# A change to a kernel

A Trainium2 kernel in raw Bass. Each change is traced through the code before it is run; then its result is given, and at the end why.

## The inputs

From the reference program:

~~~python
kernel_name = 'mk_sandwich_d1_jaxref_r4_4a7449'
_drawn_inputs = setup_inputs
def setup_inputs(seed: int=0):
    np.random.seed(seed)
    _w = jnp.asarray
    def _L0_attn_setup():
        import jax, jax.numpy as jnp
        import numpy as np
        import math
        HIDDEN = 512
        NUM_HEADS = 16
        HEAD_SIZE = HIDDEN // NUM_HEADS
        BATCH = 2
        SEQ = 512
        key = jax.random.key(seed)
        k_x, k_wq, k_bq, k_wo, k_bo = jax.random.split(key, 5)
        scale_in = 1.0 / math.sqrt(HIDDEN)
        return {'x': jax.random.normal(k_x, (BATCH, SEQ, HIDDEN), dtype=jnp.float32), 'Wqkv': jax.random.normal(k_wq, (HIDDEN, 3 * HIDDEN), dtype=jnp.float32) * scale_in, 'bqkv': jax.random.normal(k_bq, (3 * HIDDEN,), dtype=jnp.float32) * 0.01, 'Wo': jax.random.normal(k_wo, (HIDDEN, HIDDEN), dtype=jnp.float32) * scale_in, 'bo': jax.random.normal(k_bo, (HIDDEN,), dtype=jnp.float32) * 0.01}
    _L0_attn_in = _L0_attn_setup()
    def _L0_ffn_setup():
        import jax, jax.numpy as jnp
        import numpy as np
        ZERO_POINT = 128.0
        def _dequant(wq, scale):
            return (wq.astype(jnp.float32) - ZERO_POINT) * scale[:, None]
        key = jax.random.key(seed)
        ks = jax.random.split(key, 7)
        H, I = (512, 2048)
        B, S = (2, 512)
        hidden_state = jax.random.normal(ks[0], (B, S, H), dtype=jnp.float32)
        gate_w = jax.random.randint(ks[1], (I, H), 0, 64, dtype=jnp.int32)
        up_w = jax.random.randint(ks[2], (I, H), 0, 64, dtype=jnp.int32)
        down_w = jax.random.randint(ks[3], (H, I), 0, 64, dtype=jnp.int32)
        gate_scale = jax.random.uniform(ks[4], (I,), dtype=jnp.float32) * 0.02
        up_scale = jax.random.uniform(ks[5], (I,), dtype=jnp.float32) * 0.02
        down_scale = jax.random.uniform(ks[6], (H,), dtype=jnp.float32) * 0.02
        return {'hidden_state': hidden_state, 'gate_w': gate_w, 'gate_scale': gate_scale, 'up_w': up_w, 'up_scale': up_scale, 'down_w': down_w, 'down_scale': down_scale}
    _L0_ffn_in = _L0_ffn_setup()
    _d = {'L0_attn_x': _L0_attn_in['x'], 'L0_attn_Wqkv': _L0_attn_in['Wqkv'], 'L0_attn_bqkv': _L0_attn_in['bqkv'], 'L0_attn_Wo': _L0_attn_in['Wo'], 'L0_attn_bo': _L0_attn_in['bo'], 'L0_ffn_gate_w': _L0_ffn_in['gate_w'], 'L0_ffn_gate_scale': _L0_ffn_in['gate_scale'], 'L0_ffn_up_w': _L0_ffn_in['up_w'], 'L0_ffn_up_scale': _L0_ffn_in['up_scale'], 'L0_ffn_down_w': _L0_ffn_in['down_w'], 'L0_ffn_down_scale': _L0_ffn_in['down_scale']}
    _x0 = _d['L0_attn_x']
    _d['L0_attn_x'] = jax.random.normal(jax.random.fold_in(jax.random.key(seed), 1), (4, 1024, 512), dtype=_x0.dtype)
    del _x0
    return _d
def setup_inputs(seed=0):
    import zlib
    import numpy as np
    out = dict(_drawn_inputs(seed))
    spreads = {}
    factors = {}
    for name, (base, spread) in spreads.items():
        noise = np.random.default_rng([zlib.crc32(name.encode()), seed]).standard_normal(out[name].shape)
        drawn = base * np.exp(spread * noise) if base else spread * noise
        out[name] = jnp.asarray(drawn.astype(out[name].dtype))
    for name, factor in factors.items():
        out[name] = (out[name] * factor).astype(out[name].dtype)
    return out
~~~

## The kernel

This version passes the check below. Parts that the changes do not touch are left out, as marked.

~~~python
from contextlib import ExitStack
import concourse.bass as bass
from concourse import mybir
from concourse.alu_op_type import AluOpType as ALU
F32 = mybir.dt.float32
F32R = mybir.dt.float32r
F16 = mybir.dt.float16
BF16 = mybir.dt.bfloat16
I32 = mybir.dt.int32
ACT = mybir.ActivationFunctionType
AX = mybir.AxisListType
B, S, D = 4, 1024, 512
NH, HD = 16, 32
I = 2048
EPS = 1e-5
NG = 4 * B
NT = B * S // 128
XS = 1024.0
T = 4096.0
MROW = 32768.0
HBOUND = (128.0 * D) ** 2
HMAX = 60000.0
TERMS = ((0, 0), (1, 0), (0, 1))
STEPS = [(j, kb) for j in range(2) for kb in range(4 * j + 3)]
NS = len(STEPS)
def blocks(j, kb):
    d = max(0, kb - 4 * j)
    return [(kb, d * 128, d * 128)] + ([(kb + 1, 128, 384)] if d == 2 else [])
def begin(j, kb):
    return blocks(j, kb)[-1][1]
def last(j, kb):
    return kb == 4 * j + 2
FFN = [(w, c) for c in range(4) for w in range(4)] + [(4, c) for c in range(8)]
def staged(kinds, items):
    n = len(kinds)
    return [[(kinds[s], items[i - s]) for s in reversed(range(n)) if 0 <= i - s < len(items)]
            for i in range(len(items) + n - 1)]
LOTS = [[(2, 0, 384, 0)], [(1, 0, 256, 0), (0, 0, 128, 256)], [(3, 0, 512, 0)], [(6, 512, 384, 0)],
        [(5, 512, 256, 0), (4, 512, 128, 256)], [(4, 0, 512, 0)], [(5, 0, 512, 0)], [(6, 0, 512, 0)],
        [(7, 0, 512, 0)], [(7, 512, 512, 0)]]
EARLY = 2
def diagonal(qb, k0, w):
    return k0 + w == (qb + 1) * 128
LN1 = ("ln1_stats", "ln1_norm", "ln1_turn")
LN2 = ("wo_stats", "wo_z", "residual", "norm2", "turn2")
DEV_FOR = {"ln1_norm": "ln1_stats", "wo_z": "wo_stats", "norm2": "residual"}
def with_dev(job):
    return [("dev", DEV_FOR[job[0]], job[1]), job] if job[0] in DEV_FOR else [job]
def projections(n):
    b, g = divmod(n, 4)
    out = {}
    if n + 2 < NG:
        for i, s in enumerate(((1, 3, 7, 9), (0, 1, 2, 3), (1, 3, 7, 9), (1, 3, 5, 8))[g]):
            out[s] = ("qk", n + 2, i % 2, i // 2)
    if n == 0:
        for i, s in enumerate((0, 2, 5, 8)):
            out[s] = ("vproj", 4 + i)
    if b + 1 < B:
        first = 8 * b + 8 + (0, 0, 2, 6)[g]
        for i, s in enumerate(((), (7, 9), (0, 2, 5, 8), (0, 2))[g]):
            out[s] = ("vproj", first + i)
    if g == 3:
        for i, s in enumerate((5, 7, 9) if n == NG - 1 else (7, 9)):
            out[s] = ("woproj", 8 * b + i)
    elif b > 0 and g < 2:
        for i, s in enumerate(((0, 2, 5, 8), (5, 8))[g]):
            out[s] = ("woproj", 8 * b - 8 + (2, 6)[g] + i)
    return out
def row_work():
    room = {}
    for n in range(NG):
        for s, (j, kb) in enumerate(STEPS):
            room[NS * n + s] = 18 - (24 if s in (0, 3) else 10 if s == NS - EARLY else 0)
        for s, job in projections(n).items():
            room[NS * n + s] += 19 if job[0] == "qk" else 12
    cost = {"ln1_stats": 9, "ln1_turn": 7, "wo_stats": 9, "residual": 17, "turn2": 7}
    chains = []
    for n in range(NG):
        b, g = divmod(n, 4)
        chains += [(NS * n + s + 1, LN2, job[1]) for s, job in projections(n).items() if job[0] == "woproj"]
        if g == 1 and b + 1 < B:
            chains += [(NS * n + (0, 1, 2, 3, 4, 5, 6, 7)[k], LN1, 8 * b + 8 + k) for k in range(8)]
    at = {}
    untaken = 0
    chains.sort(key=lambda c: (c[1] is LN2, c[0]))
    left = [[first, list(kinds), t] for first, kinds, t in chains]
    for step in range(NS * NG + 24):
        for chain in left:
            ready, kinds, t = chain
            if ready > step or not kinds:
                continue
            kind = kinds[0]
            if kind == "wo_z" and ("wo_z", t - 2) in at and at.get(("norm2", t - 2), step) >= step:
                continue
            if kind == "ln1_stats" and t >= 10 and at.get(("ln1_norm", t - 2), step) + 2 > step:
                continue
            if kind in ("ln1_norm", "norm2") and untaken == 2 or kind in cost and room.get(step, 99) < cost[kind]:
                continue
            untaken += {"ln1_norm": 1, "norm2": 1, "ln1_turn": -1, "turn2": -1}.get(kind, 0)
            if kind in cost and step in room:
                room[step] -= cost[kind]
            at[kind, t] = step
            chain[0] = step + 1
            kinds.pop(0)
    return at
def order_of_jobs():
    plan = []
    add = plan.append
# ... lines 109 to 135 left out
    rows = {}
    for job, step in row_work().items():
        rows.setdefault(step, []).append(job)
    pend = None
    for n in range(NG):
# ... lines 141 to 146 left out
            add(("load_x2", 0))
        ends = projections(n)
        for s, (j, kb) in enumerate(STEPS):
            lot, of = (s + EARLY, n + 1) if s < NS - EARLY else (s + EARLY - NS, n + 2)
            if of < NG:
                add(("mjob", of, lot))
            if pend is not None:
                plan += [("den",) + pend, ("num",) + pend]
            plan += [("score", n, j, kb, h) for h in range(4)]
            if pend is not None and last(*pend[1:]):
                plan += [("invert",) + pend[:2], ("normalise",) + pend[:2]]
            if s == NS - EARLY and n + 1 < NG:
                plan += [("mjoin", n + 1), ("mturn", n + 1)]
            here = rows.get(NS * n + s, [])
            plan += [job for job in here if job[0] in ("ln1_turn", "turn2")]
            for job in here:
                if job[0] not in ("ln1_turn", "turn2"):
                    plan += with_dev(job)
            if n >= NG - 2:
                plan += [("ffn_load", i) for i in range(24) if ffn_step(i) == NS * (n - NG + 2) + s]
            if s in ends:
# ... lines 168 to 171 left out
    plan += [("den",) + pend, ("num",) + pend, ("invert",) + pend[:2], ("normalise",) + pend[:2]]
    tail = [with_dev(job) for s in range(12) for job in rows.get(NS * NG + s, [])]
    started = max(job[1] for job in plan if job[0] == "woproj") + 1
    for lot in staged(("woproj",) + LN2, list(range(started, NT))):
        tail.append([each for job in lot for each in with_dev(job)])
    plan += [("load_x2", 1), ("load_x1", 0), ("load_x1", 1), ("load_ds",)]
    later = []
    for n in range(130):
# ... lines 180 to 194 left out
def ffn_step(i):
    return 4 + i * (2 * NS - 4) // 24
PLAN = order_of_jobs()
def ordinals():
    seen, out = {}, {}
    for job in PLAN:
        seen[job[0]] = seen.get(job[0], 0) + 1
        out[job] = seen[job[0]]
    return out, seen
NO, TOTAL = ordinals()
STAT, DEV = {}, {}
for job in PLAN:
    if job[0] in ("ln1_stats", "wo_stats", "residual"):
# ... lines 208 to 213 left out
STAT_JOB = {no: job for job, no in STAT.items()}
TURN, NORMED = {}, {}
for job in PLAN:
    if job[0] in ("ln1_norm", "norm2"):
        NORMED[("ln1_turn" if job[0] == "ln1_norm" else "turn2", job[1])] = len(NORMED) + 1
    elif job[0] in ("ln1_turn", "turn2"):
        TURN[job] = len(TURN) + 1
TURN_OF = {no: TURN[job] for job, no in NORMED.items()}
BANK, FORMER, held = {}, {}, {}
turn, attention, feed = 0, False, False
def take(use, bank):
    BANK[use] = bank
    FORMER[use] = held.get(bank)
    held[bank] = use
for job in PLAN:
    kind = job[0]
# ... lines 230 to 237 left out
    elif kind in ("qk", "vproj", "woproj") and attention and not feed:
        take(job, 5)
        continue
    elif kind in ("qk", "vproj", "woproj", "score", "ln1_turn", "turn2", "norms", "mturn"):
# ... lines 242 to 247 left out
SMALL = {}
count = 0
for job in PLAN:
    if job[0] in ("norms", "qk_scale", "vo_scale"):
        count += {"norms": 2 if job[-1] != 3 else 1, "qk_scale": 2, "vo_scale": 3}[job[0]]
        SMALL[job] = count
LOT_NO = {job[1:]: NO[job] for job in PLAN if job[0] == "mjob"}
STEP = {(n, j, kb): NS * n + i + 1 for n in range(NG) for i, (j, kb) in enumerate(STEPS)}
DIAG = {step: i + 1 for i, step in enumerate(step for step in STEP if step[2] >= 4 * step[1])}
def down_value(n):
    return n + 1 + 3 * ((n + 1) // 16)
class Engine:
    def __init__(self, e):
        self.e, self.past = e, {}
    def wait_ge(self, sem, value):
        if self.past.get(sem.name, 0) < value:
            self.e.wait_ge(sem, value)
            self.past[sem.name] = value
def build(nc, x, wqkv, bqk, bqkv, wo, bo, wg, wu, gs, us, wd, ds, out):
    ctx = ExitStack()
    with ctx:
# ... lines 269 to 271 left out
            def __init__(self, at):
                self.at = at
            def __call__(self, name, shape, dt):
                n = 4 if dt in (F32, F32R, I32) else 2
                for s in shape[1:]:
                    n *= s
                t = nc.alloc_sbuf_tensor_at(name, shape, dt, offset=self.at)
                self.at += (n + 31) // 32 * 32
                assert self.at <= end, (name, self.at, end)
                return t
        ctx.enter_context(nc.sbuf_tensor("fence", [128, (end - base) // 4 - 32], F32))
        A = Map(base)
        a0 = A.at
        W = [A(f"w{p}", [128, 4, 1536], F16) for p in "hl"]
# ... lines 286 to 289 left out
        V = [V0, A("v1", [128, 8, 512], F32)]
        a2 = A.at
        packs = [[A(f"{c}pack{i}", [128, 4, S], F16) for c in "qk"] for i in range(2)]
        Pt = A("pt", [128, 2, 4, 512], F32)
        stage1 = A("stage1", [128, 2, 2, S], F16)
        stages = [stage0, stage1]
        tq = A("tq", [128, 2, 512], F32)
        a3 = A.at
        WO = [A(f"wo{p}", [128, 4, 512], F16) for p in "hl"]
        atT = [A(f"at{p}", [128, 5, S], F16) for p in "hl"]
        atf = A("atf", [128, 512], F32)
        rec = A("rec", [128, 512], F32)
        inv = A("inv", [128, 16], F32)
        raw1 = Map(A.at)("raw1", [128, 1024], I32)
        xin = A("xin", [128, 2, 512], F32)
        xn = A("xn", [128, 2, 512], F32)
        rows_at = A.at
        xr = A("xr", [128, 2, 512], F32)
        yt = A("yt", [128, 2, 512], F32)
        x1 = A("x1", [128, 2, 512], F32)
        x2s = A("x2s", [128, 2, 2, 4, 128], F16)
        grow = Map(rows_at)("grow", [128, 2, 2048], F32)
        assert A.at >= rows_at + 16384
        bo_b = A("bo_b", [128, 512], F32)
        bv_b = A("bv_b", [128, 512], F32)
        ident = A("ident", [128, 128], F32)
# ... lines 316 to 334 left out
        GU = Bm("gu", [128, 4, 2, I], F16)
        WD = Bm("wd", [128, 16, 512], F16)
        assert Bm.at <= a1
        R0 = Map(a2)
        wraw = R0("wraw", [128, 3, 4, 512], F32)
        woraw = R0("woraw", [128, 4, 512], F32)
        braw = R0("braw", [128, 1536], F32)
        R1 = Map(a1)
        sq = R1("sq", [128, 4, 2048], BF16)
        Bm = Map(a1)
        x1in = Bm("x1in", [128, 2, 4, 512], F32)
# ... lines 346 to 353 left out
        ps = ctx.enter_context(nc.psum_tensor("ps", [128, 8, 512], F32))
        NUM, DEN = ps[:, 6, :], ps[:, 7, :]
        x1d = nc.dram_tensor("x1d", (B * S, D), F32, kind="Internal").ap()
        x2d = nc.dram_tensor("x2d", (B * S // 128, 128, 1024), F16, kind="Internal").ap()
        xf = x.rearrange("b s d -> (b s) d")
        of = out.rearrange("b s d -> (b s) d")
        def sem(name):
            return ctx.enter_context(nc.semaphore(name))
        d_x, d_xr, d_p, d_m, d_o1, d_o2, d_i, d_j, d_raw = (
            [sem(f"d_{name}{k}") for k in range(2)]
            for name in ("x", "xr", "p", "m", "o1", "o2", "i", "j", "raw"))
# ... lines 365 to 367 left out
        s_const, s_bsq, s_bmax, s_sq, s_cn, s_cmax, s_pn, s_small, s_wh, s_wl, s_k1, s_us = (
            sem("s_" + name) for name in
            ("const", "bsq", "bmax", "sq", "cn", "cmax", "pn", "small", "wh", "wl", "k1", "us"))
        s_st, s_mv, s_var, s_rs, s_nb, s_xn, s_tr, s_xh, s_xl, s_x2h, s_x2l = (
            sem("s_" + name) for name in ("st", "mv", "var", "rs", "nb", "xn", "tr", "xh", "xl", "x2h", "x2l"))
        s_qk, s_qh, s_tq, s_ql, s_v, s_vw, s_mx, s_mr, s_mj, s_mt, s_mf, s_mg, s_ml = (
            sem("s_" + name) for name in
            ("qk", "qh", "tq", "ql", "v", "vw", "mx", "mr", "mj", "mt", "mf", "mg", "ml"))
        s_sc, s_ex, s_dg, s_den, s_num, s_dt, s_iv, s_rc, s_at, s_ah, s_al = (
            sem("s_" + name) for name in ("sc", "ex", "dg", "den", "num", "dt", "iv", "rc", "at", "ah", "al"))
        s_wo, s_yt, s_z, s_x1 = (sem("s_" + name) for name in ("wo", "yt", "z", "x1"))
        s_cv = [sem(f"s_cv{k}") for k in range(2)]
        s_g, s_u, s_sg, s_hf, s_hh, s_hl, s_dwn, s_ds, s_y, s_z2, s_fo = (
            sem("s_" + name) for name in ("g", "u", "sg", "hf", "hh", "hl", "dwn", "ds", "y", "z2", "fo"))
        def emptied(use):
            kind = use[0]
            if kind in ("gate", "up"):
                return {"gate": s_sg, "up": s_hf}[kind], use[1] + 1
            if kind == "max":
                return s_mr, reduced(*use[1:])
            return {"ln1_turn": s_xl, "turn2": s_x2l, "norms": s_cmax, "qk": s_tq, "vproj": s_vw,
                    "mturn": s_mf, "score": s_ex, "woproj": s_yt}[kind], NO[use]
        def used(no):
            job = STAT_JOB[no]
            if job[0] == "finish":
                return s_z2, NO[job]
            if job[0] == "wo_stats":
                return s_z, NO["wo_z", job[1]]
            return s_xn, NORMED["ln1_turn" if job[0] == "ln1_stats" else "turn2", job[1]]
        def N_(a, b):
            return nrm[:, a:b]
        c_v, c_o, esc, beta = N_(34, 35), N_(35, 36), N_(36, 37), N_(21, 22)
        def reduced(n, i, h):
            return 4 * (LOT_NO[n, i] - 1) + h + 1
        def rawof(m):
            return wraw[:, m, :, :] if m < 3 else woraw[:]
        def halves(m):
            return [w[:, :, m * 512:(m + 1) * 512] if m < 3 else w[:] for w in (W if m < 3 else WO)]
        def pn(m, i):
            return 6 * m + i
        def packed(n):
            return 384 * (n // 2 + 1)
        def shifted(n):
            return 32 * (n // 2 + 1)
        SCALED = SMALL[("vo_scale",)]
        def raw_of_ffn(i):
            which, c = FFN[i]
            k = i % 2
            if which < 4:
                m, half_ = divmod(which, 2)
                return (raws[k][:], (wg, wu)[m][c * 128:(c + 1) * 128, half_ * 1024:(half_ + 1) * 1024],
                        GU[:, c, m, half_ * 1024:(half_ + 1) * 1024])
            return (raws[k][:].rearrange("p (c n) -> p c n", c=2),
                    wd.rearrange("(c p) n -> p c n", p=128)[:, 2 * c:2 * c + 2, :], WD[:, 2 * c:2 * c + 2, :])
        def converted(e, jobs):
            e.wait_ge(s_cv[0], (jobs + 2) // 2)
            e.wait_ge(s_cv[1], (jobs + 1) // 2)
        def attention_over(e):
            e.wait_ge(s_sc, TOTAL["score"])
            e.wait_ge(s_ex, TOTAL["score"])
            e.wait_ge(s_dg, 2 * len(DIAG))
            e.wait_ge(s_num, TOTAL["num"])
        block = ctx.enter_context(nc.Block())
        @block.sync
        def _(sp):
            e = Engine(sp)
            wv = wqkv.rearrange("(c p) n -> p c n", p=128)
            for job in PLAN:
                kind, a = job[0], job[1:]
                if kind == "load_x" or kind == "ln1_norm" and a[0] + 2 < NT:
                    t = a[0] if kind == "load_x" else a[0] + 2
# ... lines 439 to 472 left out
                elif kind == "load_xr" or kind == "residual":
                    t = a[0]
                    if kind == "residual":
                        if t % 8 < 6:
                            e.wait_ge(s_x1, NO[job])
                            sp.dma_start(xr[:, t % 2, :], xf[(t + 2) * 128:(t + 3) * 128, :]).then_inc(d_xr[t % 2], 16)
                        e.wait_ge(s_x1, NO[job])
                        sp.dma_start(x1d[t * 128:(t + 1) * 128, :], x1[:, t % 2, :]).then_inc(d_o1[t % 2], 16)
                    else:
                        e.wait_ge(s_us, 2)
                        if t >= 2:
                            e.wait_ge(s_x1, NO["residual", t - 2])
                        sp.dma_start(xr[:, t % 2, :], xf[t * 128:(t + 1) * 128, :]).then_inc(d_xr[t % 2], 16)
                elif kind == "turn2":
                    t = a[0]
                    e.wait_ge(s_x2h, NO[job])
                    e.wait_ge(s_x2l, NO[job])
                    sp.dma_start(x2d[t], x2s[:, t % 2, :, :, :].rearrange("p a c n -> p (a c n)")
                                 ).then_inc(d_o2[t % 2], 16)
                elif kind == "ffn_fetch" or kind == "ffn_load" and a[0] + 2 < len(FFN):
                    i = a[0] if kind == "ffn_fetch" else a[0] + 2
                    if i == 1:
# ... lines 495 to 539 left out
        def _(pe):
            e = Engine(pe)
            def bank(use):
                if FORMER[use] is not None:
                    e.wait_ge(*emptied(FORMER[use]))
                return ps[:, BANK[use], :]
            for job in PLAN:
# ... lines 547 to 626 left out
                elif kind in ("den", "num"):
                    n, j, kb = a
                    b, g = divmod(n, 4)
                    ks = (STEP[a] - 1) % 2
                    if kind == "den":
                        e.wait_ge(s_const, 7)
                    if kb == 0 and (n, j) != (0, 0):
                        e.wait_ge(s_dt if kind == "den" else s_at, 2 * n + j)
                    if kb >= 4 * j:
                        e.wait_ge(s_dg, 2 * DIAG[a])
                    for kb_, at, q0 in blocks(j, kb):
                        if kind == "num":
                            e.wait_ge(s_vw, NO["vproj", b * 8 + kb_])
                        for h in range(4):
                            e.wait_ge(s_ex, NO["score", n, j, kb, h])
                            rows = slice(32 * h, 32 * h + 32)
                            heads = ones[:] if kind == "den" else V[b % 2][:, kb_, g * 128 + 32 * h:g * 128 + 32 * h + 32]
                            mm = pe.matmul((DEN if kind == "den" else NUM)[rows, q0:512], heads,
                                           Pt[:, ks, h, at:at + 512 - q0], start=kb_ == 0, stop=kb_ == 4 * j + 3)
                    mm.then_inc(s_den if kind == "den" else s_num, 1)
                elif kind == "gate_up":
                    n = a[0]
# ... lines 649 to 679 left out
        def _(act):
            e = Engine(act)
            def normalised(dst, src, job):
                m = (STAT[job] - 1) % 6
                e.wait_ge(s_nb, NO[("dev",) + job])
                return act.activation(dst, src, ACT.Identity, scale=rs[:, m, 1:2], bias=rs[:, m, 2:3])
            for job in PLAN:
# ... lines 687 to 700 left out
                elif kind in ("ln1_norm", "norm2"):
                    t = a[0]
                    no = NORMED["ln1_turn" if kind == "ln1_norm" else "turn2", t]
                    if no > 2:
                        e.wait_ge(s_tr, TURN_OF[no - 2])
                    src, of_stats = (xin, "ln1_stats") if kind == "ln1_norm" else (x1, "residual")
                    normalised(xn[:, (no - 1) % 2, :], src[:, t % 2, :], (of_stats, t)).then_inc(s_xn, 1)
                elif kind == "wo_z":
                    t = a[0]
                    if t >= 2:
                        e.wait_ge(s_xn, NORMED["turn2", t - 2])
                        e.wait_ge(d_o1[t % 2], 16 * (t // 2))
                    normalised(x1[:, t % 2, :], yt[:, t % 2, :], ("wo_stats", t)).then_inc(s_z, 1)
                elif kind == "ln1_turn":
                    t = a[0]
                    col = (t % 8) * 128
# ... lines 717 to 722 left out
                elif kind == "turn2":
                    t = a[0]
                    e.wait_ge(s_tr, TURN[job])
                    if t >= 2:
                        e.wait_ge(d_o2[t % 2], 16 * (t // 2))
                    act.activation(x2s[:, t % 2, 0, :, :], ps[:, BANK[job], :].rearrange("p (c n) -> p c n", c=4),
                                   ACT.Copy).then_inc(s_x2h, 1)
                elif kind == "qk":
                    n, m, j = a
# ... lines 732 to 745 left out
                elif kind == "score":
                    n, j, kb, h = a
                    step = STEP[a[:3]]
                    off = begin(j, kb)
                    e.wait_ge(s_small, SCALED)
                    if step > 2:
                        e.wait_ge(s_num, step - 2)
                    e.wait_ge(s_sc, NO[job])
                    act.activation(Pt[:, (step - 1) % 2, h, off:512], ps[:, BANK[job], off:512], ACT.Exp, scale=esc
                                   ).then_inc(s_ex, 1)
                elif kind == "gate_up":
                    n = a[0]
# ... lines 758 to 771 left out
        def _(dve):
            e = Engine(dve)
            def stats(src, job):
                no = STAT[job]
                if no > 3:
                    e.wait_ge(s_mv, no - 3)
                dve.bn_stats(st[:, (no - 1) % 3, :], src).then_inc(s_st, 1)
                e.wait_ge(s_st, no)
                if no > 6:
                    e.wait_ge(*used(no - 6))
                dve.bn_aggr(mv[:, (no - 1) % 6, :], st[:, (no - 1) % 3, :]).then_inc(s_mv, 1)
            def normalised(dst, src, job):
                m = (STAT[job] - 1) % 6
                e.wait_ge(s_rs, DEV[job])
                return dve.tensor_scalar(dst, src, mv[:, m, 0:1], rs[:, m, 1:2], ALU.subtract, ALU.mult)
            for job in PLAN:
# ... lines 788 to 795 left out
                    dve.tensor_tensor(xT[1][:, :, col:col + 128], ps[:, BANK[job], :].rearrange("p (c n) -> p c n", c=4),
                                      xT[0][:, :, col:col + 128], ALU.subtract).then_inc(s_xl, 1)
                elif kind == "turn2":
                    k = a[0] % 2
                    e.wait_ge(s_x2h, NO[job])
                    dve.tensor_tensor(x2s[:, k, 1, :, :], ps[:, BANK[job], :].rearrange("p (c n) -> p c n", c=4),
                                      x2s[:, k, 0, :, :], ALU.subtract).then_inc(s_x2l, 1)
                elif kind == "bias_max":
                    e.wait_ge(s_bsq, 1)
                    dve.tensor_reduce(N_(4, 7), braw[:].rearrange("p (m n) -> p m n", m=3), AX.X, ALU.max
# ... lines 806 to 891 left out
                    dve.tensor_tensor(mt16[:, 1, :], mt[:], mt16[:, 0, :], ALU.subtract).then_inc(s_ml, 1)
                elif kind == "invert":
                    n, j = a
                    e.wait_ge(s_den, STEP[n, j, 4 * j + 2])
                    dve.transpose(rec[:], DEN).then_inc(s_dt, 1)
                    e.wait_ge(s_dt, NO[job])
                    dve.reciprocal(inv[:], rec[:, 0:512:32]).then_inc(s_iv, 1)
                    e.wait_ge(s_iv, NO[job])
                    dve.transpose(rec[:], inv[:].unsqueeze(2).to_broadcast([128, 16, 32])).then_inc(s_rc, 1)
                elif kind == "normalise":
                    n, j = a
                    if NO[job] > 1:
                        e.wait_ge(s_al, NO[job] - 1)
                    e.wait_ge(s_rc, NO[job])
                    e.wait_ge(s_num, STEP[n, j, 4 * j + 2])
                    dve.scalar_tensor_tensor(out=atf[:], in0=NUM, scalar=beta, in1=rec[:], op0=ALU.mult, op1=ALU.mult
                                             ).then_inc(s_at, 1)
                elif kind == "woproj":
                    t = a[0]
                    e.wait_ge(s_small, SCALED)
                    e.wait_ge(d_rows, 96)
                    if t >= 2:
                        e.wait_ge(s_z, NO["wo_z", t - 2])
                    e.wait_ge(s_wo, NO[job])
                    dve.scalar_tensor_tensor(out=yt[:, t % 2, :], in0=ps[:, BANK[job], :], scalar=c_o, in1=bo_b[:],
                                             op0=ALU.mult, op1=ALU.add).then_inc(s_yt, 1)
# ... lines 918 to 921 left out
                elif kind == "residual":
                    t = a[0]
                    k = t % 2
                    e.wait_ge(d_xr[k], 16 * (t // 2 + 1))
                    e.wait_ge(s_z, NO["wo_z", t])
                    dve.tensor_tensor(x1[:, k, :], x1[:, k, :], xr[:, k, :], ALU.add).then_inc(s_x1, 1)
                    e.wait_ge(s_x1, NO[job])
                    stats(x1[:, k, :], job)
                elif kind == "ffn_load" and a[0] % 2 == 0:
                    i = a[0]
                    e.wait_ge(s_qk, TOTAL["qk"])
# ... lines 933 to 976 left out
        def _(pool):
# ... lines 978 to 994 left out
            def deviation(job, scale):
                no = DEV[job]
                m = (STAT[job] - 1) % 6
                e.wait_ge(s_mv, STAT[job])
                pool.tensor_scalar(rs[:, m, 0:1], mv[:, m, 1:2], EPS, scale ** -2, ALU.add, ALU.mult).then_inc(s_var, 1)
                e.wait_ge(s_const, 10)
                e.wait_ge(s_var, no)
                pool.tensor_tensor(rs[:, m, 1:2], rs[:, m, 0:1], half[:, 0:1], ALU.pow).then_inc(s_rs, 1)
            for job in PLAN:
# ... lines 1004 to 1037 left out
                                       stage[:, m, 0, j * 512:(j + 1) * 512], ALU.subtract).then_inc(s_ql, 1)
                elif kind == "score" and a[3] % 2 == 1 and a[2] >= 4 * a[1]:
                    n, j, kb, h = a
                    of = Pt[:, (STEP[a[:3]] - 1) % 2, h - 1:h + 1, begin(j, kb):blocks(j, kb)[0][1] + 128].rearrange(
                        "p h (b n) -> p h b n", n=128)
                    e.wait_ge(s_ex, NO[job])
                    pool.affine_select(out=of, in_=of, compare_op=ALU.is_ge, fill=0.0, base=0,
                                       pattern=[[0, 2], [0, len(blocks(j, kb))], [1, 128]], channel_multiplier=-1
                                       ).then_inc(s_dg, 1)
                elif kind == "normalise":
                    n, j = a
                    b, g = divmod(n, 4)
                    cols = slice(j * 512, (j + 1) * 512)
                    if n >= 5:
                        e.wait_ge(s_wo, NO["woproj", 8 * ((n - 5) // 4) + 4 * j + 3])
                    e.wait_ge(s_at, NO[job])
                    pool.tensor_copy(atT[0][:, n % 5, cols], atf[:]).then_inc(s_ah, 1)
                    e.wait_ge(s_ah, NO[job])
                    pool.tensor_tensor(atT[1][:, n % 5, cols], atf[:], atT[0][:, n % 5, cols], ALU.subtract).then_inc(s_al, 1)
                elif kind == "ffn_load" and a[0] % 2 == 1:
                    i = a[0]
                    e.wait_ge(s_qk, TOTAL["qk"])
# ... lines 1060 to 1066 left out
def kernel(L0_attn_x, L0_attn_Wqkv, L0_attn_bqkv, L0_attn_Wo, L0_attn_bo, L0_ffn_gate_w, L0_ffn_gate_scale,
# ... lines 1068 to 1087 left out
    args = {k: nc.dram_tensor("in_" + k, a.shape, mybir.dt.from_np(a.dtype), kind="ExternalInput").ap()
            for k, a in arrays.items()}
    out = nc.dram_tensor("out_x", (B, S, D), F32, kind="ExternalOutput").ap()
# ... lines 1091 to 1094 left out
~~~

## The check

Each version is built for the chip and then run in the instruction-level simulator with its race detector on. The run must end, and the outputs must be finite and agree with the reference within bounds. A version can fail by a data race, a semaphore race, a deadlock, NaN or inf, wrong values, a read of memory that it has not written, or a refusal by the build. The simulator fills memory that was never written with NaN and refuses most reads of bytes that still belong to an earlier tile.

## Change 1, to the kernel above

~~~diff
--- before.py
+++ after.py
@@ -50,7 +50,7 @@
     b, g = divmod(n, 4)
     out = {}
     if n + 2 < NG:
-        for i, s in enumerate(((1, 3, 7, 9), (0, 1, 2, 3), (1, 3, 7, 9), (1, 3, 5, 8))[g]):
+        for i, s in enumerate(((0, 2, 3, 7) if b else (1, 3, 7, 9), (0, 1, 2, 3), (1, 3, 7, 9), (1, 3, 5, 8))[g]):
             out[s] = ("qk", n + 2, i % 2, i // 2)
     if n == 0:
         for i, s in enumerate((0, 2, 5, 8)):
@@ -63,7 +63,7 @@
         for i, s in enumerate((5, 7, 9) if n == NG - 1 else (7, 9)):
             out[s] = ("woproj", 8 * b + i)
     elif b > 0 and g < 2:
-        for i, s in enumerate(((0, 2, 5, 8), (5, 8))[g]):
+        for i, s in enumerate(((1, 5, 8, 9), (5, 8))[g]):
             out[s] = ("woproj", 8 * b - 8 + (2, 6)[g] + i)
     return out
 def row_work():
@@ -90,7 +90,7 @@
             if ready > step or not kinds:
                 continue
             kind = kinds[0]
-            if kind == "wo_z" and ("wo_z", t - 2) in at and at.get(("norm2", t - 2), step) >= step:
+            if kind == "residual" and ("wo_stats", t - 2) in at and at.get(("turn2", t - 2), step) >= step:
                 continue
             if kind == "ln1_stats" and t >= 10 and at.get(("ln1_norm", t - 2), step) + 2 > step:
                 continue
@@ -147,21 +147,27 @@
             add(("load_x2", 0))
         ends = projections(n)
         for s, (j, kb) in enumerate(STEPS):
+            here = rows.get(NS * n + s, [])
+            plan += [("dev", DEV_FOR[job[0]], job[1]) for job in here if job[0] in DEV_FOR]
             lot, of = (s + EARLY, n + 1) if s < NS - EARLY else (s + EARLY - NS, n + 2)
             if of < NG:
                 add(("mjob", of, lot))
             if pend is not None:
-                plan += [("den",) + pend, ("num",) + pend]
+                summed = pend[1] == 1 and pend[2] < 4
+                if not summed:
+                    add(("den",) + pend)
+                add(("num",) + pend)
+                if summed and pend[2] > 0:
+                    add(("sum",) + pend)
+                if s == NS - 1:
+                    add(("den", n, 1, 0))
             plan += [("score", n, j, kb, h) for h in range(4)]
             if pend is not None and last(*pend[1:]):
                 plan += [("invert",) + pend[:2], ("normalise",) + pend[:2]]
             if s == NS - EARLY and n + 1 < NG:
                 plan += [("mjoin", n + 1), ("mturn", n + 1)]
-            here = rows.get(NS * n + s, [])
             plan += [job for job in here if job[0] in ("ln1_turn", "turn2")]
-            for job in here:
-                if job[0] not in ("ln1_turn", "turn2"):
-                    plan += with_dev(job)
+            plan += [job for job in here if job[0] not in ("ln1_turn", "turn2")]
             if n >= NG - 2:
                 plan += [("ffn_load", i) for i in range(24) if ffn_step(i) == NS * (n - NG + 2) + s]
             if s in ends:
@@ -172,8 +178,10 @@
     plan += [("den",) + pend, ("num",) + pend, ("invert",) + pend[:2], ("normalise",) + pend[:2]]
     tail = [with_dev(job) for s in range(12) for job in rows.get(NS * NG + s, [])]
     started = max(job[1] for job in plan if job[0] == "woproj") + 1
-    for lot in staged(("woproj",) + LN2, list(range(started, NT))):
-        tail.append([each for job in lot for each in with_dev(job)])
+    left = list(range(started, NT))
+    for i in range(2 * len(left) + len(LN2) - 1):
+        tail.append([each for k, t in enumerate(left) if 0 <= i - 2 * k <= len(LN2)
+                     for each in with_dev(((("woproj",) + LN2)[i - 2 * k], t))])
     plan += [("load_x2", 1), ("load_x1", 0), ("load_x1", 1), ("load_ds",)]
     later = []
     for n in range(130):
@@ -252,6 +260,13 @@
         count += {"norms": 2 if job[-1] != 3 else 1, "qk_scale": 2, "vo_scale": 3}[job[0]]
         SMALL[job] = count
 LOT_NO = {job[1:]: NO[job] for job in PLAN if job[0] == "mjob"}
+SUMMED = [i for i, (j, kb) in enumerate(STEPS) if j == 1 and kb < 4]
+PBUF, BEFORE, used_by = {}, {}, {}
+for step in range(1, NS * NG + 1):
+    n, i = divmod(step - 1, NS)
+    buf = 2 if i == SUMMED[0] else (n * (NS - 1) + i - (i > SUMMED[0])) % 2
+    PBUF[step], BEFORE[step] = buf, used_by.get(buf)
+    used_by[buf] = step
 STEP = {(n, j, kb): NS * n + i + 1 for n in range(NG) for i, (j, kb) in enumerate(STEPS)}
 DIAG = {step: i + 1 for i, step in enumerate(step for step in STEP if step[2] >= 4 * step[1])}
 def down_value(n):
@@ -290,26 +305,22 @@
         V = [V0, A("v1", [128, 8, 512], F32)]
         a2 = A.at
         packs = [[A(f"{c}pack{i}", [128, 4, S], F16) for c in "qk"] for i in range(2)]
-        Pt = A("pt", [128, 2, 4, 512], F32)
+        Pt = A("pt", [128, 3, 4, 512], F32)
+        grow = Map(A.at - 16384)("grow", [128, 2, 2048], F32)
         stage1 = A("stage1", [128, 2, 2, S], F16)
         stages = [stage0, stage1]
         tq = A("tq", [128, 2, 512], F32)
         a3 = A.at
         WO = [A(f"wo{p}", [128, 4, 512], F16) for p in "hl"]
         atT = [A(f"at{p}", [128, 5, S], F16) for p in "hl"]
-        atf = A("atf", [128, 512], F32)
         rec = A("rec", [128, 512], F32)
         inv = A("inv", [128, 16], F32)
         raw1 = Map(A.at)("raw1", [128, 1024], I32)
         xin = A("xin", [128, 2, 512], F32)
         xn = A("xn", [128, 2, 512], F32)
-        rows_at = A.at
         xr = A("xr", [128, 2, 512], F32)
         yt = A("yt", [128, 2, 512], F32)
-        x1 = A("x1", [128, 2, 512], F32)
-        x2s = A("x2s", [128, 2, 2, 4, 128], F16)
-        grow = Map(rows_at)("grow", [128, 2, 2048], F32)
-        assert A.at >= rows_at + 16384
+        x2s = A("x2s", [128, 2, 4, 128], F16)
         bo_b = A("bo_b", [128, 512], F32)
         bv_b = A("bv_b", [128, 512], F32)
         ident = A("ident", [128, 128], F32)
@@ -339,6 +350,7 @@
         wraw = R0("wraw", [128, 3, 4, 512], F32)
         woraw = R0("woraw", [128, 4, 512], F32)
         braw = R0("braw", [128, 1536], F32)
+        assert R0.at <= a2 + 40960
         R1 = Map(a1)
         sq = R1("sq", [128, 4, 2048], BF16)
         Bm = Map(a1)
@@ -375,6 +387,7 @@
             ("qk", "qh", "tq", "ql", "v", "vw", "mx", "mr", "mj", "mt", "mf", "mg", "ml"))
         s_sc, s_ex, s_dg, s_den, s_num, s_dt, s_iv, s_rc, s_at, s_ah, s_al = (
             sem("s_" + name) for name in ("sc", "ex", "dg", "den", "num", "dt", "iv", "rc", "at", "ah", "al"))
+        s_sum = sem("s_sum")
         s_wo, s_yt, s_z, s_x1 = (sem("s_" + name) for name in ("wo", "yt", "z", "x1"))
         s_cv = [sem(f"s_cv{k}") for k in range(2)]
         s_g, s_u, s_sg, s_hf, s_hh, s_hl, s_dwn, s_ds, s_y, s_z2, s_fo = (
@@ -432,6 +445,11 @@
         def _(sp):
             e = Engine(sp)
             wv = wqkv.rearrange("(c p) n -> p c n", p=128)
+            def load_xr(t):
+                if t >= 2:
+                    e.wait_ge(d_o1[t % 2], 16 * (t // 2))
+                    e.wait_ge(s_xn, NORMED["turn2", t - 2])
+                sp.dma_start(xr[:, t % 2, :], xf[t * 128:(t + 1) * 128, :]).then_inc(d_xr[t % 2], 16)
             for job in PLAN:
                 kind, a = job[0], job[1:]
                 if kind == "load_x" or kind == "ln1_norm" and a[0] + 2 < NT:
@@ -473,22 +491,17 @@
                 elif kind == "load_xr" or kind == "residual":
                     t = a[0]
                     if kind == "residual":
-                        if t % 8 < 6:
-                            e.wait_ge(s_x1, NO[job])
-                            sp.dma_start(xr[:, t % 2, :], xf[(t + 2) * 128:(t + 3) * 128, :]).then_inc(d_xr[t % 2], 16)
                         e.wait_ge(s_x1, NO[job])
-                        sp.dma_start(x1d[t * 128:(t + 1) * 128, :], x1[:, t % 2, :]).then_inc(d_o1[t % 2], 16)
+                        sp.dma_start(x1d[t * 128:(t + 1) * 128, :], xr[:, t % 2, :]).then_inc(d_o1[t % 2], 16)
                     else:
-                        e.wait_ge(s_us, 2)
-                        if t >= 2:
-                            e.wait_ge(s_x1, NO["residual", t - 2])
-                        sp.dma_start(xr[:, t % 2, :], xf[t * 128:(t + 1) * 128, :]).then_inc(d_xr[t % 2], 16)
+                        load_xr(t)
                 elif kind == "turn2":
                     t = a[0]
+                    if t % 8 < 6:
+                        load_xr(t + 2)
                     e.wait_ge(s_x2h, NO[job])
                     e.wait_ge(s_x2l, NO[job])
-                    sp.dma_start(x2d[t], x2s[:, t % 2, :, :, :].rearrange("p a c n -> p (a c n)")
-                                 ).then_inc(d_o2[t % 2], 16)
+                    sp.dma_start(x2d[t], x2s[:].rearrange("p a c n -> p (a c n)")).then_inc(d_o2[t % 2], 16)
                 elif kind == "ffn_fetch" or kind == "ffn_load" and a[0] + 2 < len(FFN):
                     i = a[0] if kind == "ffn_fetch" else a[0] + 2
                     if i == 1:
@@ -627,11 +640,15 @@
                 elif kind in ("den", "num"):
                     n, j, kb = a
                     b, g = divmod(n, 4)
-                    ks = (STEP[a] - 1) % 2
+                    ks = PBUF[STEP[a]]
                     if kind == "den":
                         e.wait_ge(s_const, 7)
-                    if kb == 0 and (n, j) != (0, 0):
-                        e.wait_ge(s_dt if kind == "den" else s_at, 2 * n + j)
+                        if kb == 4 * j and (n, j) != (0, 0):
+                            e.wait_ge(s_dt, 2 * n + j)
+                        if kb < 4 * j:
+                            e.wait_ge(s_sum, 2 * NO["sum", n, 1, 3])
+                    elif kb == 0 and (n, j) != (0, 0):
+                        e.wait_ge(s_at, 2 * n + j)
                     if kb >= 4 * j:
                         e.wait_ge(s_dg, 2 * DIAG[a])
                     for kb_, at, q0 in blocks(j, kb):
@@ -642,7 +659,9 @@
                             rows = slice(32 * h, 32 * h + 32)
                             heads = ones[:] if kind == "den" else V[b % 2][:, kb_, g * 128 + 32 * h:g * 128 + 32 * h + 32]
                             mm = pe.matmul((DEN if kind == "den" else NUM)[rows, q0:512], heads,
-                                           Pt[:, ks, h, at:at + 512 - q0], start=kb_ == 0, stop=kb_ == 4 * j + 3)
+                                           Pt[:, ks, h, at:at + 512 - q0],
+                                           start=kb_ == (4 * j if kind == "den" else 0),
+                                           stop=kb_ == 4 * j + 3)
                     mm.then_inc(s_den if kind == "den" else s_num, 1)
                 elif kind == "gate_up":
                     n = a[0]
@@ -703,14 +722,11 @@
                     no = NORMED["ln1_turn" if kind == "ln1_norm" else "turn2", t]
                     if no > 2:
                         e.wait_ge(s_tr, TURN_OF[no - 2])
-                    src, of_stats = (xin, "ln1_stats") if kind == "ln1_norm" else (x1, "residual")
+                    src, of_stats = (xin, "ln1_stats") if kind == "ln1_norm" else (xr, "residual")
                     normalised(xn[:, (no - 1) % 2, :], src[:, t % 2, :], (of_stats, t)).then_inc(s_xn, 1)
                 elif kind == "wo_z":
                     t = a[0]
-                    if t >= 2:
-                        e.wait_ge(s_xn, NORMED["turn2", t - 2])
-                        e.wait_ge(d_o1[t % 2], 16 * (t // 2))
-                    normalised(x1[:, t % 2, :], yt[:, t % 2, :], ("wo_stats", t)).then_inc(s_z, 1)
+                    normalised(yt[:, t % 2, :], yt[:, t % 2, :], ("wo_stats", t)).then_inc(s_z, 1)
                 elif kind == "ln1_turn":
                     t = a[0]
                     col = (t % 8) * 128
@@ -723,9 +739,9 @@
                 elif kind == "turn2":
                     t = a[0]
                     e.wait_ge(s_tr, TURN[job])
-                    if t >= 2:
-                        e.wait_ge(d_o2[t % 2], 16 * (t // 2))
-                    act.activation(x2s[:, t % 2, 0, :, :], ps[:, BANK[job], :].rearrange("p (c n) -> p c n", c=4),
+                    if t >= 1:
+                        e.wait_ge(d_o2[(t - 1) % 2], 16 * ((t - 1) // 2 + 1))
+                    act.activation(x2s[:, 0, :, :], ps[:, BANK[job], :].rearrange("p (c n) -> p c n", c=4),
                                    ACT.Copy).then_inc(s_x2h, 1)
                 elif kind == "qk":
                     n, m, j = a
@@ -748,10 +764,17 @@
                     step = STEP[a[:3]]
                     off = begin(j, kb)
                     e.wait_ge(s_small, SCALED)
-                    if step > 2:
-                        e.wait_ge(s_num, step - 2)
+                    if BEFORE[step] is not None:
+                        before = divmod(BEFORE[step] - 1, NS)
+                        e.wait_ge(s_num, BEFORE[step])
+                        if before[1] == SUMMED[0]:
+                            e.wait_ge(s_den, NO["den", before[0], 1, 0])
+                        elif before[1] in SUMMED:
+                            e.wait_ge(s_sum, 2 * NO[("sum", before[0]) + STEPS[before[1]]])
+                    if step > 1:
+                        e.wait_ge(s_us, 2)
                     e.wait_ge(s_sc, NO[job])
-                    act.activation(Pt[:, (step - 1) % 2, h, off:512], ps[:, BANK[job], off:512], ACT.Exp, scale=esc
+                    act.activation(Pt[:, PBUF[step], h, off:512], ps[:, BANK[job], off:512], ACT.Exp, scale=esc
                                    ).then_inc(s_ex, 1)
                 elif kind == "gate_up":
                     n = a[0]
@@ -796,10 +819,9 @@
                     dve.tensor_tensor(xT[1][:, :, col:col + 128], ps[:, BANK[job], :].rearrange("p (c n) -> p c n", c=4),
                                       xT[0][:, :, col:col + 128], ALU.subtract).then_inc(s_xl, 1)
                 elif kind == "turn2":
-                    k = a[0] % 2
                     e.wait_ge(s_x2h, NO[job])
-                    dve.tensor_tensor(x2s[:, k, 1, :, :], ps[:, BANK[job], :].rearrange("p (c n) -> p c n", c=4),
-                                      x2s[:, k, 0, :, :], ALU.subtract).then_inc(s_x2l, 1)
+                    dve.tensor_tensor(x2s[:, 1, :, :], ps[:, BANK[job], :].rearrange("p (c n) -> p c n", c=4),
+                                      x2s[:, 0, :, :], ALU.subtract).then_inc(s_x2l, 1)
                 elif kind == "bias_max":
                     e.wait_ge(s_bsq, 1)
                     dve.tensor_reduce(N_(4, 7), braw[:].rearrange("p (m n) -> p m n", m=3), AX.X, ALU.max
@@ -892,7 +914,9 @@
                     dve.tensor_tensor(mt16[:, 1, :], mt[:], mt16[:, 0, :], ALU.subtract).then_inc(s_ml, 1)
                 elif kind == "invert":
                     n, j = a
-                    e.wait_ge(s_den, STEP[n, j, 4 * j + 2])
+                    e.wait_ge(s_den, NO["den", n, j, 4 * j + 2])
+                    if NO[job] > 1:
+                        e.wait_ge(s_al, NO[job] - 1)
                     dve.transpose(rec[:], DEN).then_inc(s_dt, 1)
                     e.wait_ge(s_dt, NO[job])
                     dve.reciprocal(inv[:], rec[:, 0:512:32]).then_inc(s_iv, 1)
@@ -900,18 +924,16 @@
                     dve.transpose(rec[:], inv[:].unsqueeze(2).to_broadcast([128, 16, 32])).then_inc(s_rc, 1)
                 elif kind == "normalise":
                     n, j = a
-                    if NO[job] > 1:
-                        e.wait_ge(s_al, NO[job] - 1)
                     e.wait_ge(s_rc, NO[job])
                     e.wait_ge(s_num, STEP[n, j, 4 * j + 2])
-                    dve.scalar_tensor_tensor(out=atf[:], in0=NUM, scalar=beta, in1=rec[:], op0=ALU.mult, op1=ALU.mult
+                    dve.scalar_tensor_tensor(out=rec[:], in0=NUM, scalar=beta, in1=rec[:], op0=ALU.mult, op1=ALU.mult
                                              ).then_inc(s_at, 1)
                 elif kind == "woproj":
                     t = a[0]
                     e.wait_ge(s_small, SCALED)
                     e.wait_ge(d_rows, 96)
                     if t >= 2:
-                        e.wait_ge(s_z, NO["wo_z", t - 2])
+                        e.wait_ge(s_x1, NO["residual", t - 2])
                     e.wait_ge(s_wo, NO[job])
                     dve.scalar_tensor_tensor(out=yt[:, t % 2, :], in0=ps[:, BANK[job], :], scalar=c_o, in1=bo_b[:],
                                              op0=ALU.mult, op1=ALU.add).then_inc(s_yt, 1)
@@ -924,9 +946,9 @@
                     k = t % 2
                     e.wait_ge(d_xr[k], 16 * (t // 2 + 1))
                     e.wait_ge(s_z, NO["wo_z", t])
-                    dve.tensor_tensor(x1[:, k, :], x1[:, k, :], xr[:, k, :], ALU.add).then_inc(s_x1, 1)
+                    dve.tensor_tensor(xr[:, k, :], yt[:, k, :], xr[:, k, :], ALU.add).then_inc(s_x1, 1)
                     e.wait_ge(s_x1, NO[job])
-                    stats(x1[:, k, :], job)
+                    stats(xr[:, k, :], job)
                 elif kind == "ffn_load" and a[0] % 2 == 0:
                     i = a[0]
                     e.wait_ge(s_qk, TOTAL["qk"])
@@ -1038,12 +1060,21 @@
                                        stage[:, m, 0, j * 512:(j + 1) * 512], ALU.subtract).then_inc(s_ql, 1)
                 elif kind == "score" and a[3] % 2 == 1 and a[2] >= 4 * a[1]:
                     n, j, kb, h = a
-                    of = Pt[:, (STEP[a[:3]] - 1) % 2, h - 1:h + 1, begin(j, kb):blocks(j, kb)[0][1] + 128].rearrange(
+                    of = Pt[:, PBUF[STEP[a[:3]]], h - 1:h + 1, begin(j, kb):blocks(j, kb)[0][1] + 128].rearrange(
                         "p h (b n) -> p h b n", n=128)
                     e.wait_ge(s_ex, NO[job])
                     pool.affine_select(out=of, in_=of, compare_op=ALU.is_ge, fill=0.0, base=0,
                                        pattern=[[0, 2], [0, len(blocks(j, kb))], [1, 128]], channel_multiplier=-1
                                        ).then_inc(s_dg, 1)
+                elif kind == "sum":
+                    n, j, kb = a
+                    e.wait_ge(s_num, STEP[n, 1, 0])
+                    for h in (0, 2):
+                        e.wait_ge(s_ex, NO["score", n, j, kb, h + 1])
+                        if kb > 1:
+                            e.wait_ge(s_sum, 2 * NO[job] - 3 + h // 2)
+                        pool.tensor_tensor(Pt[:, 2, h:h + 2, :], Pt[:, 2, h:h + 2, :], Pt[:, PBUF[STEP[a]], h:h + 2, :],
+                                           ALU.add).then_inc(s_sum, 1)
                 elif kind == "normalise":
                     n, j = a
                     b, g = divmod(n, 4)
@@ -1051,9 +1082,9 @@
                     if n >= 5:
                         e.wait_ge(s_wo, NO["woproj", 8 * ((n - 5) // 4) + 4 * j + 3])
                     e.wait_ge(s_at, NO[job])
-                    pool.tensor_copy(atT[0][:, n % 5, cols], atf[:]).then_inc(s_ah, 1)
+                    pool.tensor_copy(atT[0][:, n % 5, cols], rec[:]).then_inc(s_ah, 1)
                     e.wait_ge(s_ah, NO[job])
-                    pool.tensor_tensor(atT[1][:, n % 5, cols], atf[:], atT[0][:, n % 5, cols], ALU.subtract).then_inc(s_al, 1)
+                    pool.tensor_tensor(atT[1][:, n % 5, cols], rec[:], atT[0][:, n % 5, cols], ALU.subtract).then_inc(s_al, 1)
                 elif kind == "ffn_load" and a[0] % 2 == 1:
                     i = a[0]
                     e.wait_ge(s_qk, TOTAL["qk"])
~~~

### Trace

1. The hunks in order.
- `projections`: in groups with b>0, g=0, qk moves to steps 0,2,3,7 and woproj to 1,5,8,9.
- `row_work`: the `wo_z` gate becomes a gate on `residual` against `turn2` of t-2.
- `order_of_jobs`: `dev` goes to the head of each step. For j=1, kb<4, `den` is dropped, `sum` is added for kb 1 to 3, and `den(n,1,0)` is added at s=9. The tail lots are spaced by two.
- `PBUF`/`BEFORE`: `Pt` gets three slots.
- Memory: `Pt` +8192, `atf` -2048, `x1` -4096, `x2s` -2048; `grow` moves onto `Pt[1:3]`.
- `s_sum` is new. SP gets `load_xr(t)`, and `xr` is now the residual and norm2 buffer.
- PE: `den` waits and `start`. ACT: norm2 source, `wo_z` in place, single `x2s`, score waits.
- DVE: `rec` replaces `atf`; woproj waits on `s_x1`; residual writes `xr`. Pool: the sum, and copies from `rec`.

2. Space: +8192 -2048 -4096 -2048 = 0 bytes, so the total is unchanged. The packs take 32768 bytes, so `Pt[0]` is a2+32768..40960 and `Pt[1:3]` is a2+40960..57344. `grow` at `A.at - 16384` is exactly those last two slots. R0 holds 24576+8192+6144=38912 bytes, so the new assert holds and the raw weights do not touch `grow`.

3. Can scores overwrite `grow` while it is read? PBUF[1]=0 and PBUF[2]=1. Step 1 writes only slot 0, and every later step has `if step > 1: e.wait_ge(s_us, 2)`. The old `load_xr` used that same threshold before overwriting `grow`. The producers of `s_us` are in left-out lines, so whether any follows the first scores in the plan cannot be seen.

4. Slot sequence. In group 0, indices 0..9 use 0,1,0,2,1,0,1,0,1,0; group 1 starts at 9%2=1, so alternation continues. Index 4 waits for index 1, index 5 for 2, index 6 for 4 (plus its sum), index 8 for 6 (plus its sum). `sum` of index 6 stands in the plan at index 7, before score index 8. Slot 2 is reused in group n+1 after `den(n,1,0)`. For unsummed steps `s_num` alone is waited: PE issues `den` before `num`, and the Trainium skill's TensorE page says matmuls complete in program order, so `den` is covered.

5. Are the `s_sum` values right? Each sum adds 2. With NO=2 the waits are 1 and 2, which are the two increments of NO=1; with NO=3 they are 3 and 4. In group n, NO=3n+2 gives 6n+1 and 6n+2, matching that group's first sum. For kb=1 the prior writer of slot 2 is ACT, covered by a later `s_ex` value, and the reader `num(n,1,0)` by `e.wait_ge(s_num, STEP[n, 1, 0])`. The operands are F32 in SBUF on Pool, the output is exactly in place, and no PSUM is touched.

6. DEN accumulation. For j=1 PE order is kb 4 (index 8), kb 5 and then kb 0 (index 9), kb 6 (next group). `start=kb_ == 4` covers q0=0, all 512 columns, each head in its own quadrant. `den(n,1,0)` adds the summed slot with start false, after `2*NO["sum",n,1,3]`. Block 7 is the stop. The first den of each j waits `s_dt` at 2n+j, the count of earlier inverts. `invert` now waits `NO["den", ...]`, an ordinal matching one increment per den job. The denominator contains all eight blocks.

7. `rec` instead of `atf`. The next writer is the first transpose of the next invert; `e.wait_ge(s_al, NO[job] - 1)` comes before it, so Pool has read both times. Within DVE, `s_dt`, `s_iv` and `s_rc` order transpose, reciprocal, transpose and the in-place multiply. Pool's `normalise` may wait for woproj: (5,0) needs tile 3, issued at step 45; (5,1) needs tile 7 at step 58 and is itself planned at 60. For n=9, tile 11 is issued at group 8, index 5. No cycle there.

8. `projections` keys: g=0, b>0 gives {0,2,3,7} and {1,5,8,9}; vproj is empty there. No job is overwritten.

9. Can DVE wait on itself at woproj? `s_x1` of residual t-2 must precede woproj t in the plan, and `row_work` does not state this, so the schedule is run by hand.
Tile 0: woproj 37, stats 38, z 39; step 40 has room 18-24+19=13, less than 17, so residual falls at 41 (room 30). Woproj 2 is at 41, and rows stand before `ends`, so it passes narrowly.
Residual 1 at 42, turn2(0) at 43, residual 2 at 45, woproj 3 at 45. Residual 3 at 48 (room 20); woproj 4 needs residual 2, and woproj 5 at 49 needs residual 3.
With LN1 competing, residual 4 is at 51 and residual 5 at 55; woproj 6 is at 55 and woproj 7 at 58.
Last batch: tile 24 stats 156, z 157; step 158 has room 8, so residual is at 159, ahead of woproj 26 in that step.
In the tail, residual t is at 2k+3 and woproj t+2 at 2k+4.

10. `xr`. `load_xr(t+2)` is issued in SP's `turn2(t)`; it waits for the x1d store of t (count t//2+1) and for norm2(t). Both precede it in the plan. Residual t+2 on DVE must stand after turn2(t): the new gate enforces it in the steps (turn2(0)=43, residual 2=45), and the tail has 2k+5 against 2k+7. norm2 follows `s_nb`, hence `s_mv`, so the statistics have read `xr`.
The plan positions of `load_xr` for t=8b and 8b+1 are left out. They would need to follow SP's residual of t-2; residual 6 lands near 59 and 7 shortly after, while the consumers start around step 80.

11. `yt` in place: wo_z follows the statistics through `s_nb`; residual reads `yt` after `s_z`; the next woproj waits `s_x1`. The removed `s_xn` and `d_o1` waits guarded `x1`, which is gone; their equivalents sit in `load_xr`.

12. Single `x2s`: ACT waits `d_o2[(t-1)%2]` at 16*((t-1)//2+1), the store of t-1. DVE writes half 1 after `s_x2h`. SP's load before that store waits only on norm2 and an already issued DMA.

13. `dev` at the step head: its statistics belong to an earlier step, since `chain[0] = step + 1`. Slots of `mv` and `rs` are still guarded by `used(no - 6)`.

14. FFN overlays in `Pt` use `attention_over`. The last sum precedes `den(15,1,0)`, which precedes the final num, so `s_num` covers the new accesses. The remaining overlay map is left out.

15. Weighing: no printed line yields a fault. The riskiest access is Pool's in-place sum in `Pt[:, 2]`, closed by `e.wait_ge(s_num, STEP[n, 1, 0])` and den's `s_sum` wait. The narrowest ordering is woproj 2 after residual 0 at step 41. Residual risk lies in the hidden places of `load_xr` and `s_us`, which would show as a hang. The forecast is a pass.

Verdict before the run: it passes the check (chance of passing: 79 in 100).

### Result

The version passed the check. It also gave the right result on a Trainium2 chip.

## Why change 1 passed

A near version deadlocked:

~~~text
DeadlockException: Deadlock detected!
simulate(): machine quiescent with 55 timeline(s) still parked — deadlock:
  core 0 I-12270: parked on SemWait { wait: SyncWait { sync_type: semaphore, id: 165, ant_name: Some("s_sc"), wait_mode: sem_ge_imm, wait_value: Some(166), wait_reg: None }, receive_overhead_ns: 8 }
  core 0 I-15319: parked on SemWait { wait: SyncWait { sync_type: semaphore, id: 180, ant_name: Some("s_x1"), wait_mode: sem_ge_imm, wait_value: Some(1), wait_reg: None }, receive_overhead_ns: 11 }
[cut]
~~~

From that version to this one:

~~~diff
--- before.py
+++ after.py
@@ -51,5 +51,5 @@
     out = {}
     if n + 2 < NG:
-        for i, s in enumerate(((1, 3, 7, 9), (0, 1, 2, 3), (1, 3, 7, 9), (1, 3, 5, 8))[g]):
+        for i, s in enumerate(((0, 2, 3, 7) if b else (1, 3, 7, 9), (0, 1, 2, 3), (1, 3, 7, 9), (1, 3, 5, 8))[g]):
             out[s] = ("qk", n + 2, i % 2, i // 2)
     if n == 0:
@@ -64,5 +64,5 @@
             out[s] = ("woproj", 8 * b + i)
     elif b > 0 and g < 2:
-        for i, s in enumerate(((0, 2, 5, 8), (5, 8))[g]):
+        for i, s in enumerate(((1, 5, 8, 9), (5, 8))[g]):
             out[s] = ("woproj", 8 * b - 8 + (2, 6)[g] + i)
     return out
~~~

The weakest place is DVE's own order at `woproj`. The changed line `e.wait_ge(s_x1, NO["residual", t - 2])` waits on a signal that DVE itself raises in `residual`, so residual t-2 must stand earlier in `PLAN`. This rule comes from the code: DVE is one instruction stream.

Tile 0 has woproj at 37, statistics at 38 and `wo_z` at 39. `residual` costs 17, and at step 40 the room is 18-24 plus whatever `projections` puts there.

In the near version woproj 2 sits at step 40, so the room is 6. Residual 0 moves to 41, behind the wait that needs it. The message's `s_x1` wait of 1 is the value residual 0 gives; the parked instruction is likely that woproj or SP's store of tile 0. The `s_sc` wait of 166 is the second score of group 4, index 1, where PE likely stalled in turn.

In this version `((1, 5, 8, 9), (5, 8))` puts woproj 2 at 41, and qk takes steps 0, 2, 3, 7, which frees 1 and 9. Room at 40 is 13, so residual 0 is still at 41, but rows are planned before `ends`, so it precedes woproj 2.

The trace in hindsight. The forecast was right. Step 9 decided it: it found the DVE self-wait and ran the schedule by hand. Recounted, residuals 0 to 5 fall at 41, 42, 45, 48, 51 and 55, and tile 24's at 159, as written. The slot sequence of step 4, the `s_sum` values of step 5 and the space total of step 2 also hold.

Step 9 did not run groups 8 and 12 or the handover from the rows to the tail. Step 15 called Pool's sum the riskiest access, but it also named woproj 2 after residual 0 as the narrowest ordering, which is where the near version hung.

Steps 3, 10 and 14 rested partly on left-out lines: the `s_us` producers, the places of `load_xr` and the FFN overlays. The pass settles those doubts for this version.

To carry over. When a wait is moved to a signal that the same engine raises in a later stage of another tile, run the static schedule with its room limits and confirm that the raising job stands earlier in that engine's program. Check the tightest step, including the order of jobs inside it.
